# A change to a kernel

A Trainium2 kernel in raw Bass. Each change is traced through the code before it is run; then its result is given, and at the end why.

## The inputs

From the reference program:

~~~python
kernel_name = 'mk_seq_preln_d1_jaxref_r4_e9ffb5'
~~~

The reference program's inputs, by name, type and shape:

~~~text
L0_attn_x: float32 [2, 2048, 256]
L0_attn_Wq: float32 [256, 256]
L0_attn_bq: float32 [256]
L0_attn_Wk: float32 [256, 256]
L0_attn_bk: float32 [256]
L0_attn_Wv: float32 [256, 256]
L0_attn_bv: float32 [256]
L0_attn_Wo: float32 [256, 256]
L0_attn_bo: float32 [256]
L0_attn_decay_params: float32 [16, 2]
L0_attn_mix_weights: float32 [16, 2]
L0_ffn_W1: float32 [1024, 256]
L0_ffn_b1: float32 [1024]
L0_ffn_W2: float32 [256, 1024]
L0_ffn_b2: float32 [256]
~~~

## The kernel

This version passes the check below. Parts that the changes do not touch are left out, as marked.

~~~python
from contextlib import ExitStack
import concourse.bass as bass
from concourse import mybir
F32 = mybir.dt.float32
F16 = mybir.dt.float16
ALU = mybir.AluOpType
ACT = mybir.ActivationFunctionType
AX = mybir.AxisListType
P = 128
BATCH, SEQ, EMBED = 2, 2048, 256
HEADS, HEAD_DIM, DECAYS = 16, 16, 2
FF = 4 * EMBED
EC = EMBED // P
FC = FF // P
BLOCKS = SEQ // P
PAIRS = HEADS // 2
STEPS = BATCH * PAIRS
GROUP = 512
TILES = GROUP // P
GROUPS = BATCH * SEQ // GROUP
HALF = SEQ // 2
LEVELS = (1024, 512, 256, 128)
RAW = len(LEVELS)
ROWS = DECAYS * HEAD_DIM
SIDES = 2 * HEADS
STACK = 3 * ROWS
MAXROWS = 2
SCALE = 32.0
W_SCALE = 64.0
MAXUNIT = 1024.0
LN_EPS = 1e-5
Q_EPS = 1e-5
QUADS = 16
def lead(ap, n):
    p, x = ap.shape
    return ap.unsqueeze(1).broadcast_to([p, n, x])
def normalize(nc, dve, x, out, stats, mv, rstd, spare, step, sqrt_in, sqrt_out, sqrt_count, last):
# ... lines 38 to 45 left out
    dve.wait_ge(sqrt_out, sqrt_count)
    step(nc.vector.reciprocal(rstd[:], rstd[:]))
    for t in range(TILES):
        ins = nc.vector.tensor_scalar(out[:, t], x[:, t], mv[:, t, 0:1], rstd[:, t:t + 1], ALU.subtract, ALU.mult)
    last(ins)
def spread_hat(eng, scr, first, last):
    row = scr["hat_row"][first:last]
    return eng.dma_start(scr["hat"][first:last].rearrange("h p x -> p h x"),
                         row.unsqueeze(0).broadcast_to([P, last - first, 2 * P]))
def for_groups(eng, body):
    with eng.Fori(0, GROUPS // 2 - 1) as i:
        for u in range(2):
            body(2 * i + u, u, 2)
    body(GROUPS - 2, 0, 1)
    body(GROUPS - 1, 1, 0)
class PairBuilder:
    CHUNKS = 2 * (RAW + 1)
    def __init__(self, nc, scr, sb, sem):
        self.nc, self.scr = nc, scr
        self.hi = sb("hi", [P, RAW + 1, SEQ], F16)
        self.lo = sb("lo", [P, RAW + 1, SEQ], F16)
        self.qk = sb("qk", [P, SEQ])
        self.table = sb("table_in", [P, 2 * HALF])
        self.decayed = sb("decayed", [P, 2, HALF])
        self.qk_in = sem("qk_in")
        self.decayed_ready, self.hi_ready, self.lo_ready = sem("decayed_ready"), sem("hi_ready"), sem("lo_ready")
    LOADS = 6
    def load(self, sp, pair):
        half = P // 2
        tables = self.scr["table"].rearrange("(k h s) n x -> k h s n x", k=2, s=2)
        for k, name in enumerate(("q", "k")):
            rows = self.scr[name].rearrange("b m (h r) t -> (b m h) r t", r=ROWS)[pair]
            sp.dma_start(self.qk[k * half:(k + 1) * half], rows.unsqueeze(1).broadcast_to([ROWS, DECAYS, SEQ])
                         ).then_inc(self.qk_in, QUADS)
# ... lines 80 to 85 left out
    def loaded(self, builds):
        return self.LOADS * QUADS * (builds + 1)
    def at(self, c):
        return (RAW if c < 2 else (c - 2) // 2), c % 2
    def half_view(self, t, level, side):
        if level == RAW:
            return t[:, side * HALF:(side + 1) * HALF].unsqueeze(1)
        hs = LEVELS[level]
        return t.rearrange("p (r s x) -> p r s x", s=2, x=hs)[:, :, side, :]
    def factors(self, level, side):
        hs = LEVELS[level]
        part = self.table[:, 2 * HALF - hs:2 * HALF] if side == 0 else self.table[:, 0:hs]
        return lead(part, HALF // hs)
    def source(self, c):
        level, side = self.at(c)
        if level == RAW:
            return self.half_view(self.qk[:], level, side)
        return self.decayed[:, c % 2].rearrange("p (r x) -> p r x", x=LEVELS[level])
    def w_rows(self):
        return self.qk[:], self.table[:]
    def w_turned(self):
        return (self.hi[:, 0].rearrange("p (c f) -> p c f", c=EC), self.hi[:, 1].rearrange("p (c e) -> p c e", c=FC))
    def w_turns(self):
        w1t, w2t = self.w_turned()
        return [w1t[:, q // 2, q % 2 * 512:(q % 2 + 1) * 512] for q in range(4)] + \
               [w2t[:, 2 * q:2 * q + 2].rearrange("p c e -> p (c e)") for q in range(4)]
    def ternary(self):
        return self.hi[:, 2], self.hi[:, 3]
    def sums_home(self):
        home = self.lo[:].rearrange("p l x -> p (l x)").bitcast(F32)
        size = 2 * EC * GROUP
        sums = [home[:, u * size:(u + 1) * size].rearrange("p (c r x) -> p c r x", c=EC, r=2) for u in range(2)]
        return sums, home[:, 2 * size:2 * size + EC * GROUP].rearrange("p (c x) -> p c x", c=EC)
    def below(self):
        return self.hi[:, 4]
    def multiply(self, ops, c):
        level, side = self.at(c)
        ops.tensor_tensor(self.source(c), self.half_view(self.qk[:], level, side),
                          self.factors(level, side), ALU.mult).then_inc(self.decayed_ready, 1)
    def cast(self, act, c, builds):
        level, side = self.at(c)
        if level < RAW:
            act.wait_ge(self.decayed_ready, (self.CHUNKS - 2) * builds + c - 1)
        self.nc.scalar.copy(self.half_view(self.hi[:, level], level, side), self.source(c)).then_inc(self.hi_ready, 1)
    def rest(self, eng, ops, c, builds):
        level, side = self.at(c)
        eng.wait_ge(self.hi_ready, self.CHUNKS * builds + c + 1)
        ops.tensor_tensor(self.half_view(self.lo[:, level], level, side), self.source(c),
                                     self.half_view(self.hi[:, level], level, side), ALU.subtract).then_inc(self.lo_ready, 1)
def token_block(nc, a, keep, builder, scr):
    ident, wot = keep["ident"], keep["wot"]
    with ExitStack() as ctx:
        def sb(name, shape, dt=F32):
            return ctx.enter_context(nc.sbuf_tensor(name, shape, dt))
        def sem(name):
            return ctx.enter_context(nc.semaphore(name))
        wn = sb("wn", [P, 4, EC, EMBED])
        wo_turned = sb("wo_turned", [P, EC, EMBED])
        w_hi = sb("w_hi", [P, 3, EC, EMBED], F16)
        w_lo = sb("w_lo", [P, 3, EC, EMBED], F16)
        bv_all = sb("bv_all", [P, EMBED])
        qbias = sb("qbias", [P, 2])
        kbias = sb("kbias", [P, 2])
# ... lines 149 to 157 left out
        hat = sb("hat", [HEADS, 2 * P])
        x = sb("x_tokens", [P, 2, TILES, EMBED])
        xt_hi = sb("xt_hi", [P, 2, EC, GROUP], F16)
        xt_lo = sb("xt_lo", [P, 2, EC, GROUP], F16)
# ... lines 162 to 168 left out
        turn = ctx.enter_context(nc.psum_tensor("turn", [P, EC, GROUP], F32))
        v_bank = ctx.enter_context(nc.psum_tensor("v_bank", [P, 2, 512], F32))
        qk_bank = ctx.enter_context(nc.psum_tensor("qk_bank", [P, 4, GROUP], F32))
# ... lines 172 to 187 left out
        DVE_STEPS = 3
        STORES = 1 + 2 + 2
        HALF_GROUPS = GROUPS // BATCH
# ... lines 191 to 193 left out
        def _(sp):
            def load_x(g, u):
                sp.dma_start(x[:, u], x_groups[g]).then_inc(x_loaded[u], QUADS)
            def store(b, at, kb, g, u, x_after=True):
                sp.wait_ge(v_taken, 2 * g + 4)
                sp.dma_start(scr["v"][b].rearrange("h p k c -> p h k c")[:, :, bass.ds(kb, TILES)],
                             v_out[:, u]).then_inc(stored[u], QUADS)
                if x_after:
# ... lines 202 to 205 left out
                for m in range(2):
                    sp.dma_start(scr["k"][b, m, :, bass.ds(at, GROUP)], k_out[:, u, m, :]).then_inc(stored[u], QUADS)
                for m in range(2):
                    sp.dma_start(scr["q"][b, m, :, bass.ds(at, GROUP)], q_out[:, u, m, :]).then_inc(stored[u], QUADS)
            load_x(0, 0)
            for m, name in ((2, "Wv"), (1, "Wk"), (0, "Wq"), (3, "Wo")):
# ... lines 212 to 221 left out
            sp.wait_ge(tables_out, 2 * QUADS)
            spread_hat(sp, scr, 0, 2).then_inc(hat_spread, QUADS)
            for u in range(2):
                sp.wait_ge(stored[u], (HALF_GROUPS // 2 + 1) * STORES * QUADS)
# ... lines 226 to 234 left out
        def _(pool):
            steps = [0]
            def then(ins):
                steps[0] += 1
                ins.then_inc(pool_step, 1)
                pool.wait_ge(pool_step, steps[0])
# ... lines 241 to 275 left out
            pool.wait_ge(power_ready, 2)
            pool.dma_start(scr["table"], power[:]).then_inc(tables_out, QUADS)
            sides = ((0, P - 1, 2 * HALF - P + 1), (P - 1, P, 0))
            nc.gpsimd.memset(hat[:, 2 * P - 1:2 * P], 0.0)
# ... lines 280 to 287 left out
            pool.wait_ge(hat_ready, 1)
            pool.dma_start(scr["hat_row"], hat[:]).then_inc(tables_out, QUADS)
        @block.vector
        def _(dve):
            steps = [0]
            def first(ins):
                steps[0] += 1
                ins.then_inc(dve_first, 1)
                dve.wait_ge(dve_first, steps[0])
            def x_hat_of(g, u):
                taken = [0]
                def step(ins):
                    taken[0] += 1
                    ins.then_inc(dve_step, 1)
                    dve.wait_ge(dve_step, DVE_STEPS * g + taken[0])
                dve.wait_ge(x_loaded[u], QUADS * (g // 2 + 1))
                normalize(nc, dve, x[:, u], x[:, u], stats, mv, rstd, spare, step, sqrt_in, sqrt_out, g + 1,
                          lambda ins: ins.then_inc(hat_done, 1))
            def x_t_of(g, u):
                dve.wait_ge(xt_act, g + 2)
                dve.wait_ge(qk_done, 4 * g + 4)
                nc.vector.tensor_tensor(xt_lo[:, u], turn[:], xt_hi[:, u], ALU.subtract).then_inc(xt_dve, 1)
# ... lines 310 to 320 left out
            first(nc.vector.tensor_reduce(mix_hm[:], mix_h[:], AX.X, ALU.add))
            first(nc.vector.reciprocal(mix_hm[:], mix_hm[:]))
            first(nc.vector.tensor_scalar(mix_h[:], mix_h[:], mix_hm[:, 0:1], None, ALU.mult))
            first(nc.vector.tensor_scalar(mix_hat[:], mix_h[0:HEADS], 0.5, None, ALU.mult))
# ... lines 325 to 333 left out
            def product(c):
                if c == 2:
                    dve.wait_ge(builder.qk_in, builder.loaded(0))
                if c >= 4:
                    dve.wait_ge(builder.lo_ready, c - 1)
                builder.multiply(nc.vector, c)
            def rest(c):
                builder.rest(dve, nc.vector, c, 0)
# ... lines 342 to 380 left out
        def _(act):
# ... lines 382 to 384 left out
            for name, tile in (("bq", q_bias_in), ("bk", k_bias_in)):
                act.dma_start(tile[:], a[name].rearrange("(c p) -> p c", p=P),
                              allow_slow_non_contiguous=True).then_inc(small_in, QUADS)
            act.dma_start(bv_all[:], bass.AP(a["bv"].tensor, 0, [[0, P], [1, EMBED]])).then_inc(small_in, QUADS)
            for name, tile in (("bo", keep["bo_all"]), ("b2", keep["b2_all"])):
                act.dma_start(tile[:], bass.AP(a[name].tensor, 0, [[0, P], [1, EMBED]])).then_inc(later_in, QUADS)
            act.dma_start(keep["b1_col"][:], a["b1"].rearrange("(c p) -> p c", p=P),
                          allow_slow_non_contiguous=True).then_inc(later_in, QUADS)
            def root(g):
                act.wait_ge(sqrt_in, g + 1)
                nc.scalar.activation(rstd[:], rstd[:], ACT.Sqrt).then_inc(sqrt_out, 1)
            def x_t_of(g, u):
                act.wait_ge(turned, g + 2)
                act.wait_ge(qk_done, 4 * g + 4)
                nc.scalar.copy(xt_hi[:, u], turn[:]).then_inc(xt_act, 1)
# ... lines 400 to 439 left out
        def _(pe):
            def turn_x(g, u):
                pe.wait_ge(hat_done, g + 1)
                pe.wait_ge(xt_dve, g + 1)
                pe.wait_ge(xt_act, g + 1)
                for c in range(EC):
                    for t in range(TILES):
                        last = nc.tensor.transpose(turn[:, c, t * P:(t + 1) * P], x[:, u, t, c * P:(c + 1) * P], ident[:])
                last.then_inc(turned, 1)
            def turn_w(m):
                for ec in range(EC):
                    for fc in range(EC):
                        src = wo_turned if m == 3 else wn[:, m]
                        last = nc.tensor.transpose(qk_bank[:, m, (ec * EC + fc) * P:(ec * EC + fc + 1) * P],
                                                   src[:, fc, ec * P:(ec + 1) * P], ident[:])
                last.then_inc(w_turned, 1)
# ... lines 456 to 460 left out
            for m in (2, 1, 0, 3):
                if m == 3:
                    pe.wait_ge(wo_ready, 2)
                turn_w(m)
            pe.wait_ge(w_taken, 4)
            pe.wait_ge(w_lo_ready, 3)
            def body(g, u, more):
                pe.wait_ge(xt_dve, g + 2)
                pe.wait_ge(xt_act, g + 2)
                pe.wait_ge(v_taken, 2 * g + 2)
                parts = [(c, x_part, w_part) for c in range(EC)
                         for x_part, w_part in ((xt_hi, w_hi), (xt_lo, w_hi), (xt_hi, w_lo))]
                for t in range(TILES):
                    for j, (c, x_part, w_part) in enumerate(parts):
                        last = nc.tensor.matmul(v_bank[:, t // 2, (t % 2) * EMBED:(t % 2 + 1) * EMBED],
                                                x_part[:, u, c, t * P:(t + 1) * P], w_part[:, 2, c],
                                                start=(j == 0), stop=(j == len(parts) - 1), skip_group_check=True)
                    if t % 2:
                        last.then_inc(v_done, 1)
                if more >= 1:
                    turn_x(g + 1, 1 - u)
                for k, (w, m) in enumerate(((1, 0), (1, 1), (0, 0), (0, 1))):
                    if k == 0:
                        pe.wait_ge(k_taken, 2 * g + 2)
                    if k == 2:
                        pe.wait_ge(q_taken, 2 * g + 2)
                    for j, (c, x_part, w_part) in enumerate(parts):
                        last = nc.tensor.matmul(qk_bank[:, k], w_part[:, w, c, m * P:(m + 1) * P], x_part[:, u, c],
                                                start=(j == 0), stop=(j == len(parts) - 1))
                    last.then_inc(qk_done, 1)
            for_groups(pe, body)
SLOTS = BLOCKS * 2
UNIT_SLOTS = BLOCKS // 2
UNITS = 4
LEAD = UNIT_SLOTS + 4
RING = 3
ITEMS = 4
RED_SLOT, TURN_SLOT = 4, 5
RING_STEP = ITEMS * SLOTS + UNITS
AHEAD_ITEMS = ITEMS * LEAD + 1
EXPS = 2 * SLOTS
W_TURNS = 8
TOTAL_BANK = RING - 1
INVERT_SLOTS = (9, 10)
ATTN_SLOT, TOTAL_SLOT, ROOT_SLOT, Z_SLOT, SPLIT_SLOT = 22, 23, 24, 26, 27
W_SLOT = SLOTS - 5
def for_steps(body):
    for i in range(STEPS):
        body(i, i, i + 1 < STEPS)
def ring_item(slot, k):
    turns = sum(1 for s in range(min(slot, 0), max(slot, 0)) if s % UNIT_SLOTS == TURN_SLOT and s >= 1 - UNIT_SLOTS)
    return ITEMS * slot + k + (turns if slot > 0 else -turns)
def turn_item(slot, more):
    return ring_item(slot, ITEMS) if more or slot < SLOTS - LEAD else ring_item(SLOTS - LEAD, 0)
def turn_taken(slot, more, o):
    return RING_STEP * o + turn_item(slot, more) + AHEAD_ITEMS + 1
def score_parts(block, side):
    at = block * P
    parts = []
    for level, hs in enumerate(LEVELS):
        mate = (at // hs) ^ 1
        for col in range(mate * hs, (mate + 1) * hs, min(hs, 512)):
            parts.append((level, col, min(hs, 512)))
    parts.append((RAW, at, P))
    return [p for p in parts if side is None or p[1] // HALF == side]
def attention_and_ffn_block(nc, a, keep, builder, scr, out):
    ident, wot = keep["ident"], keep["wot"]
    w1t, w2t = builder.w_turned()
    PART = HEADS * GROUP // P
    with ExitStack() as ctx:
        def sb(name, shape, dt=F32):
            return ctx.enter_context(nc.sbuf_tensor(name, shape, dt))
        def sem(name):
            return ctx.enter_context(nc.semaphore(name))
        q_stack = [sb(f"q_stack{h}", [STACK + MAXROWS, 2, RAW + 1, HALF], F16) for h in range(2)]
        k_stack = [sb(f"k_stack{h}", [STACK + MAXROWS, RAW + 1, SEQ], F16) for h in range(2)]
        probs = sb("probs", [P, 4, HALF])
        diag = [sb(f"diag{h}", [P, BLOCKS, P]) for h in range(2)]
        mask = [sb(f"mask{h}", [P, P]) for h in range(2)]
        v_ones = [sb(f"v_ones{h}", [P, BLOCKS, ROWS]) for h in range(2)]
        part_max = sb("part_max", [P, 2, UNIT_SLOTS, 5])
        row_max = sb("row_max", [P, 2, UNIT_SLOTS])
        max_repeated = sb("max_repeated", [P, MAXROWS * RAW, UNIT_SLOTS])
        max_rows = sb("max_rows", [MAXROWS * RAW * UNIT_SLOTS, P], F16)
        unit = sb("unit", [P, 1])
        warm = sb("warm", [P, 1])
        ones = sb("ones", [P, P])
        abs_sum = sb("abs_sum", [P, 2])
        cut = sb("cut", [P, 2])
        neg_cut = sb("neg_cut", [P, 2])
        heads_out = sb("heads_out", [P, 2, 512])
        tile = [ctx.enter_context(nc.psum_tensor(f"tile{t}", [P, 2, 512], F32)) for t in range(2)]
        ring = ctx.enter_context(nc.psum_tensor("ring", [P, RING + 1, 512], F32))
        acc = ring[:, RING]
        sums_in, early_inv = builder.sums_home()
        heads = [sums_in[u][:, :, 0] for u in range(2)]
        inv_all = [early_inv, sb("inv_next", [P, EC, GROUP])[:]]
        x_in = diag[0][:].rearrange("p b x -> p (b x)").rearrange("p (u t e) -> p u t e", u=2, t=TILES)
        y = builder.decayed[:].rearrange("p u (t e) -> p u t e", t=TILES)
        z = sb("z", [P, TILES, EMBED])
        z_hi = sb("z_hi", [P, EC, GROUP], F16)
        z_lo = sb("z_lo", [P, EC, GROUP], F16)
        hidden = probs[:].rearrange("p b (f x) -> p (b f) x", x=GROUP)
        h_hi = diag[1][:].rearrange("p b x -> p (b x)").bitcast(F16).rearrange("p (f x) -> p f x", f=FC)
        h_lo = builder.qk[:].bitcast(F16).rearrange("p (f x) -> p f x", f=FC)
        result = builder.table[:].rearrange("p (u t e) -> p u t e", u=2, t=TILES)
        p_sums_in = sb("p_sums_in", [P, 2, 2, PART])
        p_sums = sb("p_sums", [P, PART])
        inv = sb("inv", [P, PART])
        stats = sb("stats2", [P, TILES, 6])
        mv = sb("mv2", [P, TILES, 2])
        rstd = sb("rstd2", [P, TILES])
        b2_part = sb("b2_part", [P, 2, EMBED], F16)
        b2_rest = sb("b2_rest", [P, EMBED])
        b2_rows = sb("b2_rows", [P, EMBED], F16)
        pick = sb("pick", [P, P], F16)
        attn = ring[:, 0:2].rearrange("p b (t e) -> p (b t) e", e=EMBED)
        turn = ring[:, 0:2]
        down = ring[:, 2:4].rearrange("p b (t e) -> p (b t) e", e=EMBED)
        def up(f):
            return tile[f // 2 % 2][:, f % 2]
        tile_full = sem("tile_full")
        exp_done = sem("exp_done")
        probs_used = sem("probs_used")
        ring_full = sem("ring_full")
        ring_free = sem("ring_free")
        acc_full, acc_free = sem("acc_full"), sem("acc_free")
        out_stored = [sem(f"out_stored{h}") for h in range(2)]
        blocks_seen = sem("blocks_seen")
        max_ready, max_seen = sem("max_ready"), sem("max_seen")
        repeated_ready = sem("repeated_ready")
        rows_in = sem("rows_in")
        diag_ready = sem("diag_ready")
        stack_free = [sem(f"stack_free{h}") for h in range(2)]
        raw_in = [sem(f"raw_in{h}") for h in range(2)]
        k_in = [[sem(f"k_in{h}_{x}") for x in range(2)] for h in range(2)]
        q_in = [[[sem(f"q_in{h}_{half}_{x}") for x in range(2)] for half in range(2)] for h in range(2)]
        mask_in = [sem(f"mask_in{h}") for h in range(2)]
        v_in = [sem(f"v_in{h}") for h in range(2)]
        qk_in, lo_ready = builder.qk_in, builder.lo_ready
        unit_ready, const_ready = sem("unit_ready"), sem("const_ready")
        hat_in = sem("hat_in")
        ffn_w_in, sums_ready = sem("ffn_w_in"), sem("sums_ready")
        total_ready, cuts_ready = sem("total_ready"), sem("cuts_ready")
        below_ready, ternary_ready = sem("below_ready"), sem("ternary_ready")
        w_turned, w_taken = sem("ffn_w_turned"), sem("ffn_w_taken")
        LO_ROWS = RAW * UNIT_SLOTS
        CHUNKS = builder.CHUNKS
        PART_DMAS = 3
        w_rows = builder.w_rows()
        ternary, below = builder.ternary(), builder.below()
        w_turns = builder.w_turns()
        def turn_bank(q):
            return ring[:, (TOTAL_BANK + q) % RING]
        sums_loaded = [sem(f"sums_loaded{u}") for u in range(2)]
        x_loaded = [sem(f"x_loaded2_{u}") for u in range(2)]
        stored = [sem(f"out_done{u}") for u in range(2)]
        sums_added, heads_ready, x_bias_ready = sem("sums_added"), sem("heads_ready"), sem("x_bias_ready")
        attn_done, y_ready, stats_ready, mv_ready = sem("attn_done"), sem("y_ready"), sem("stats_ready"), sem("mv_ready")
        sqrt_in, sqrt_out, rstd_ready = sem("sqrt_in2"), sem("sqrt_out2"), sem("rstd_ready")
        z_ready, turned = sem("z_ready"), sem("turned2")
        z_hi_ready, z_lo_ready = sem("z_hi_ready"), sem("z_lo_ready")
        up_done, up_taken, h_lo_ready = sem("up_done"), sem("up_taken"), sem("h_lo_ready")
        down_done, result_ready = sem("down_done"), sem("result_ready")
        p_sums_loaded = [sem(f"p_sums_loaded{u}") for u in range(2)]
        p_sums_added, inv_ready, inv_stored = sem("p_sums_added"), sem("inv_ready"), sem("inv_stored")
        inv_in = [sem(f"inv_in{u}") for u in range(2)]
        b2_step, b2_ready = sem("b2_step"), sem("b2_ready")
        LAG = 2
        x_groups = a["x"].rearrange("b s e -> (b s) e").rearrange("(g t p) e -> g p t e", t=TILES, p=P)
        out_groups = out.rearrange("b s e -> (b s) e").rearrange("(g t p) e -> g p t e", t=TILES, p=P)
        out_scr = scr["out"].rearrange("b f (c h) (r q k d) t -> k b f q c r d h t", c=EC, r=2, q=2, k=2)[0]
        p_scr = scr["out"].rearrange("b f h (r q k d) t -> k d b f q r h t", r=2, q=2, k=2)[1, 0]
        FIRST_HALF = QUADS * (1 + 2 * PAIRS)
        ALL_STEPS = QUADS * (1 + 2 * STEPS)
        def place(g):
            return g // 4, g // 2 % 2, g % 2
        block = ctx.enter_context(nc.Block())
        masks = bass.AP(scr["hat"].tensor, P - 1, [[4 * P * P, PAIRS], [2 * P * P, 2], [2 * P - 1, P], [1, P]])
        order = [("rest", 0), ("rest", 1), ("product", 2)]
        for c in range(3, CHUNKS):
            order += [("product", c), ("rest", c - 1)]
        order.append(("rest", CHUNKS - 1))
        pool_steps = (order[:5], order[5:14], order[14:], [])
        hi_slot = (0, 1, 3, 4, 6, 8, 9, 11, 13, 15)
        @block.sync
        def _(sp):
            def load_part(h, k, done, level, count, first, columns):
                row = (2 * k + h) * ROWS
                hi, lo = builder.hi, builder.lo
                for j, part in enumerate((hi, lo, hi) if k else (hi, hi, lo)):
                    src = part[row:row + ROWS, level:level + count, first:first + columns]
                    if k:
                        dst = k_stack[h][j * ROWS:(j + 1) * ROWS, level:level + count, first:first + columns]
                    elif columns == HALF:
                        dst = q_stack[h][j * ROWS:(j + 1) * ROWS, first // HALF, level:level + count, :]
                    else:
                        dst = q_stack[h][j * ROWS:(j + 1) * ROWS, :, level]
                    sp.dma_start(dst, src).then_inc(done, QUADS)
            def load_raw(h, builds):
                sp.wait_ge(lo_ready, CHUNKS * (builds - 1) + 2)
                for k in range(2):
                    load_part(h, k, raw_in[h], RAW, 1, 0, SEQ)
            def load_q(h, half, x):
                load_part(h, 0, q_in[h][half][x], 2 * x, 2, half * HALF, HALF)
            def load_k(h, x):
                load_part(h, 1, k_in[h][x], 2 * x, 2, 0, SEQ)
            def load_v(h, pair):
                sp.dma_start(v_ones[h][:], scr["v"].rearrange("b (h s) p k c -> (b h) s p k c", s=2)[pair, h]
                             ).then_inc(v_in[h], QUADS)
            def load_mask(h, pair):
                if pair >= 1:
                    sp.wait_ge(hat_in, QUADS)
                sp.dma_start(mask[h][:], masks[pair % PAIRS, h]
                             ).then_inc(mask_in[h], QUADS)
            def store_max_rows(h, half, taken):
                sp.wait_ge(ring_free, taken)
                sp.dma_start(q_stack[h][STACK:STACK + MAXROWS, half, 0:RAW],
                             max_rows[:]).then_inc(rows_in, QUADS)
            def store_out(i, u):
                sp.wait_ge(acc_free, UNITS * i + u + 2)
                h, half = u // 2, u % 2
                row = (i // PAIRS) * HEADS + i * 2 + (half * HEADS + h)
                sp.dma_start(scr["out"].rearrange("b f h r t -> (b f h) r t")[row], heads_out[:, u % 2]
                             ).then_inc(out_stored[u % 2], QUADS)
            def load_p_sums(g):
                u = g % 2
                if g >= 2:
                    sp.wait_ge(inv_ready, g - 1)
                for r in range(2):
                    sp.dma_start(p_sums_in[:, u, r], p_scr[place(g)][r].rearrange("h (j x) -> h j x", x=PART)
                                 ).then_inc(p_sums_loaded[u], QUADS)
            def load_sums(g):
                u = g % 2
                if g >= 2:
                    sp.wait_ge(attn_done, g - 1)
                for c in range(EC):
                    for r in range(2):
                        sp.dma_start(sums_in[u][:, c, r], out_scr[place(g)][c, r]).then_inc(sums_loaded[u], QUADS)
            def load_x(g):
                u = g % 2
                if g >= 2:
                    sp.wait_ge(y_ready, g - 1)
                sp.dma_start(x_in[:, u], x_groups[g]).then_inc(x_loaded[u], QUADS)
            def store_inverse(g):
                sp.wait_ge(inv_ready, g + 1)
                sp.dma_start(scr["inv"][g], inv[:]).then_inc(inv_stored, QUADS)
            def spread_inverse(g):
                u = g % 2
                if g >= 2:
                    sp.wait_ge(heads_ready, g - 1)
                sp.wait_ge(inv_stored, (g + 1) * QUADS)
                rows = scr["inv"][g].rearrange("(c h j) x -> c h (j x)", c=EC, h=HEADS // EC)
                for c in range(EC):
                    sp.dma_start(inv_all[u][:, c], rows[c].unsqueeze(0).broadcast_to([HEAD_DIM, HEADS // EC, GROUP])
                                 ).then_inc(inv_in[u], QUADS)
            def store_result(g):
                sp.wait_ge(result_ready, g + 1)
                sp.dma_start(out_groups[g], result[:, g % 2]).then_inc(stored[g % 2], QUADS)
            for x in range(2):
                load_k(0, x)
                load_q(0, 0, x)
            load_mask(0, 0)
            load_raw(0, 1)
            load_mask(1, 0)
            for x in range(2):
                load_q(0, 1, x)
            load_v(0, 0)
            load_raw(1, 1)
            for x in range(2):
                load_q(1, 0, x)
            builder.load(sp, 1)
            store_max_rows(0, 0, turn_taken(TURN_SLOT - UNIT_SLOTS, True, 0))
            def step(i, o, more):
                sp.wait_ge(stack_free[1], i + 1)
                for x in range(2):
                    load_k(1, x)
                    load_q(1, 1, x)
                sp.wait_ge(acc_free, UNITS * i + 1)
                load_v(1, i)
                if o > 0:
                    store_out(i - 1, UNITS - 1)
                store_max_rows(0, 1, turn_taken(TURN_SLOT, more, o))
                if o == 0:
                    spread_hat(sp, scr, 2, HEADS).then_inc(hat_in, QUADS)
                if o == STEPS - 1:
                    for h in range(2):
                        sp.wait_ge(out_stored[h], FIRST_HALF)
                    load_p_sums(0)
                    load_p_sums(1)
                    sp.wait_ge(lo_ready, CHUNKS * STEPS)
                    for m, (name, chunks) in enumerate((("W1", FC), ("W2", EC))):
                        sp.dma_start(w_rows[m].rearrange("p (c e) -> p c e", c=chunks),
                                     a[name].rearrange("(c p) e -> p c e", p=P)).then_inc(ffn_w_in, QUADS)
                    for h in range(2):
                        sp.wait_ge(raw_in[h], 2 * PART_DMAS * QUADS * STEPS)
                        for done in (*q_in[h][0], *q_in[h][1], *k_in[h]):
                            sp.wait_ge(done, PART_DMAS * QUADS * STEPS)
                    load_sums(0)
                    load_sums(1)
                if more:
                    sp.wait_ge(blocks_seen, SLOTS * i + BLOCKS + 1)
                    load_mask(0, i + 1)
                    load_raw(0, i + 2)
                store_out(i, 0)
                if o == STEPS - 1:
                    for g in range(2):
                        store_inverse(g)
                    for g in range(2):
                        spread_inverse(g)
                if more:
                    sp.wait_ge(lo_ready, CHUNKS * (i + 1) + 6)
                    load_q(0, 0, 0)
                store_max_rows(1, 0, turn_taken(UNIT_SLOTS + TURN_SLOT, more, o))
                if more:
                    sp.wait_ge(stack_free[0], i + 1)
                    load_k(0, 0)
                    sp.wait_ge(lo_ready, CHUNKS * (i + 2))
                    load_q(0, 0, 1)
                    load_k(0, 1)
                    for x in range(2):
                        load_q(0, 1, x)
                store_out(i, 1)
                if more:
                    load_v(0, i + 1)
                if o == STEPS - 1:
                    load_x(0)
                    load_x(1)
                store_max_rows(1, 1, turn_taken(2 * UNIT_SLOTS + TURN_SLOT, more, o))
                if o == STEPS - 1:
                    load_p_sums(2)
                    load_p_sums(3)
                if i + 2 < STEPS:
                    builder.load(sp, i + 2)
                if more:
                    sp.wait_ge(blocks_seen, SLOTS * i + 2 * BLOCKS + 1)
                    load_mask(1, i + 1)
                    load_raw(1, i + 2)
                store_out(i, 2)
                if more:
                    for x in range(2):
                        load_q(1, 0, x)
                    store_max_rows(0, 0, turn_taken(3 * UNIT_SLOTS + TURN_SLOT, more, o))
                if o == STEPS - 1:
                    load_x(2)
                    store_inverse(2)
                    spread_inverse(2)
                    store_out(i, UNITS - 1)
            for_steps(step)
            load_sums(2)
            for g in range(GROUPS):
                if g >= 1:
                    store_result(g - 1)
                if g == 0:
                    for h in range(2):
                        sp.wait_ge(out_stored[h], ALL_STEPS)
                if g + 4 < GROUPS:
                    load_p_sums(g + 4)
                if g + 3 < GROUPS:
                    store_inverse(g + 3)
                    spread_inverse(g + 3)
                    load_sums(g + 3)
                    load_x(g + 3)
                if g == 1:
                    for h in range(2):
                        sp.wait_ge(mask_in[h], QUADS * STEPS)
                        sp.wait_ge(v_in[h], QUADS * STEPS)
                    sp.wait_ge(qk_in, builder.loaded(STEPS - 1))
                    sp.wait_ge(rows_in, QUADS * UNITS * STEPS)
            store_result(GROUPS - 1)
            for u in range(2):
                sp.wait_ge(stored[u], GROUPS // 2 * QUADS)
        @block.gpsimd
        def _(pool):
            def free(c, builds):
                if c == 2:
                    pool.wait_ge(qk_in, builder.loaded(builds))
                pool.wait_ge(lo_ready, CHUNKS * builds + max(c - 1, 2))
            def diag_minus_max(h, half, count):
                pool.wait_ge(max_ready, count)
                part = diag[h][:, half * UNIT_SLOTS:(half + 1) * UNIT_SLOTS]
                nc.gpsimd.tensor_tensor(part, part, row_max[:, half].unsqueeze(2).broadcast_to([P, UNIT_SLOTS, P]),
                                        ALU.subtract).then_inc(diag_ready, 1)
            def add_out_bias(g):
                pool.wait_ge(x_loaded[g % 2], QUADS * (g // 2 + 1))
                nc.gpsimd.tensor_tensor(x_in[:, g % 2], x_in[:, g % 2], lead(keep["bo_all"][:], TILES), ALU.add
                                        ).then_inc(x_bias_ready, 1)
            def divide(g):
                u = g % 2
                pool.wait_ge(sums_loaded[u], 2 * EC * QUADS * (g // 2 + 1))
                nc.gpsimd.tensor_tensor(heads[u], sums_in[u][:, :, 0], sums_in[u][:, :, 1], ALU.add
                                        ).then_inc(sums_added, 1)
                pool.wait_ge(inv_in[u], EC * QUADS * (g // 2 + 1))
                pool.wait_ge(sums_added, g + 1)
                nc.gpsimd.tensor_tensor(heads[u], heads[u], inv_all[u], ALU.mult).then_inc(heads_ready, 1)
            def split_out_bias():
                steps = [0]
                def then(ins):
                    steps[0] += 1
                    ins.then_inc(b2_step, 1)
                    pool.wait_ge(b2_step, steps[0])
# ... lines 862 to 864 left out
                then(nc.gpsimd.tensor_copy(b2_part[:, 0], b2_all[:]))
                then(nc.gpsimd.tensor_tensor(b2_rest[:], b2_all[:], b2_part[:, 0], ALU.subtract))
                then(nc.gpsimd.tensor_copy(b2_part[:, 1], b2_rest[:]))
                for part in range(3):
                    then(nc.gpsimd.memset(pick[part * 32:part * 32 + 1], 1.0))
                then(nc.gpsimd.tensor_copy(b2_rows[0:1], b2_part[0:1, 0]))
                then(nc.gpsimd.tensor_copy(b2_rows[32:33], b2_part[32:33, 1]))
                nc.gpsimd.tensor_tensor(b2_rows[64:65], b2_rest[64:65], b2_part[64:65, 1], ALU.subtract
                                        ).then_inc(b2_ready, 1)
                pool.wait_ge(b2_ready, 1)
# ... lines 875 to 894 left out
        def _(act):
            def cast(c, builds):
                if c == 0:
                    act.wait_ge(qk_in, builder.loaded(builds))
                    for h in range(2):
                        act.wait_ge(raw_in[h], 2 * PART_DMAS * QUADS * builds)
                level, side = builder.at(c)
                if side == 0 and level in (0, 2):
                    for h in range(2):
                        for done in (q_in[h][0][level // 2], q_in[h][1][level // 2], k_in[h][level // 2]):
                            act.wait_ge(done, PART_DMAS * QUADS * builds)
                builder.cast(act, c, builds)
            def root(g):
                act.wait_ge(sqrt_in, g + 1)
                nc.scalar.activation(rstd[:], rstd[:], ACT.Sqrt).then_inc(sqrt_out, 1)
            def split_z(g):
                act.wait_ge(turned, g + 1)
                nc.scalar.copy(z_hi[:], turn[:]).then_inc(z_hi_ready, 1)
            def relu(g, f):
                bias = keep["b1_col"][:, f:f + 1]
                act.wait_ge(up_done, FC * g + f + 1)
                nc.scalar.activation(h_hi[:, f], up(f), ACT.Relu, bias=bias)
                nc.scalar.activation(hidden[:, f], up(f), ACT.Relu, bias=bias).then_inc(up_taken, 1)
# ... lines 918 to 925 left out
            def repeat_max(par, count):
                act.wait_ge(max_ready, count)
                nc.scalar.copy(max_repeated[:], row_max[:, par].unsqueeze(1).broadcast_to([P, MAXROWS * RAW, UNIT_SLOTS])
                               ).then_inc(repeated_ready, 1)
# ... lines 930 to 932 left out
            def step(i, o, more):
                def take_unit(u):
                    act.wait_ge(acc_full, UNITS * i + u + 1)
                    act.wait_ge(out_stored[u % 2], QUADS * (2 * i + u // 2 + 1))
                    nc.scalar.copy(heads_out[:, u % 2], acc[:]).then_inc(acc_free, 1)
                for s in range(SLOTS):
# ... lines 939 to 948 left out
                    for c in range(CHUNKS):
                        if more and hi_slot[c] == s:
                            cast(c, i + 1)
                    if not more and s == ROOT_SLOT:
                        root(0)
                    if not more and s == SPLIT_SLOT:
                        split_z(0)
                if o == STEPS - 1:
# ... lines 957 to 960 left out
                    relu(g, f)
                    if f == 3 and g + 1 < GROUPS:
                        root(g + 1)
                if g + 1 < GROUPS:
                    split_z(g + 1)
        @block.vector
        def _(dve):
            def ring_bank(n):
                return ring[:, n % RING]
            def max_block(slot, b, i, o=0):
                h, q = b // BLOCKS % 2, b % BLOCKS
                out = part_max[:, b // UNIT_SLOTS % 2, b % UNIT_SLOTS]
                for k in range(ITEMS):
                    n = ring_item(slot, k)
                    if q == 0 and k == ITEMS - 1:
                        dve.wait_ge(mask_in[h], QUADS * (i + 1 + b // SLOTS))
                    dve.wait_ge(ring_full, RING_STEP * o + n + AHEAD_ITEMS + 1)
                    if k < ITEMS - 1:
                        nc.vector.tensor_reduce(out[:, k:k + 1], ring_bank(n), AX.X, ALU.max).then_inc(ring_free, 1)
                        continue
                    nc.vector.tensor_reduce(out[:, 3:4], ring_bank(n)[:, 0:3 * P], AX.X,
                                            ALU.max).then_inc(blocks_seen, 1)
                    nc.vector.tensor_tensor_reduce(out=diag[h][:, q], in0=ring_bank(n)[:, 3 * P:4 * P], in1=mask[h][:],
                                                   scale=1.0, scalar=-3.0e38, op0=ALU.mult, op1=ALU.max,
                                                   accum_out=out[:, 4:5]).then_inc(ring_free, 1)
            def finish_max(par, seen, count):
                dve.wait_ge(blocks_seen, seen)
                if count is not None:
                    dve.wait_ge(diag_ready, count)
                nc.vector.tensor_reduce(row_max[:, par], part_max[:, par], AX.X, ALU.max).then_inc(max_ready, 1)
            def split_max(slot, unit_count, more=True, o=0):
                n = turn_item(slot, more)
                dve.wait_ge(ring_full, RING_STEP * o + n + AHEAD_ITEMS + 1)
                if unit_count is not None:
                    dve.wait_ge(rows_in, QUADS * unit_count)
                src = ring_bank(n)[0:MAXROWS * LO_ROWS, 0:P]
                nc.vector.tensor_scalar(max_rows[:], src, -1.0 / MAXUNIT, None, ALU.mult).then_inc(max_seen, 1)
                dve.wait_ge(max_seen, (unit_count if unit_count is not None else 0) + 1)
                nc.vector.scalar_tensor_tensor(out=max_rows[LO_ROWS:], in0=src[LO_ROWS:], scalar=-1.0 / MAXUNIT,
                                               in1=max_rows[LO_ROWS:], op0=ALU.mult,
                                               op1=ALU.subtract).then_inc(ring_free, 1)
            def invert(g):
                u = g % 2
                dve.wait_ge(p_sums_loaded[u], 2 * QUADS * (g // 2 + 1))
                if g >= 1:
                    dve.wait_ge(inv_stored, QUADS * g)
                nc.vector.tensor_tensor(p_sums[:], p_sums_in[:, u, 0], p_sums_in[:, u, 1], ALU.add).then_inc(p_sums_added, 1)
                dve.wait_ge(p_sums_added, g + 1)
                nc.vector.reciprocal(inv[:], p_sums[:]).then_inc(inv_ready, 1)
            def divide(g):
                u = g % 2
                dve.wait_ge(sums_loaded[u], 2 * EC * QUADS * (g // 2 + 1))
                nc.vector.tensor_tensor(heads[u], sums_in[u][:, :, 0], sums_in[u][:, :, 1], ALU.add
                                        ).then_inc(sums_added, 1)
                dve.wait_ge(inv_in[u], EC * QUADS * (g // 2 + 1))
                dve.wait_ge(sums_added, g + 1)
                nc.vector.tensor_tensor(heads[u], heads[u], inv_all[u], ALU.mult).then_inc(heads_ready, 1)
            def residual(g):
                dve.wait_ge(attn_done, g + 1)
                dve.wait_ge(x_bias_ready, g + 1)
                if g >= 2:
                    dve.wait_ge(result_ready, g - 1)
                nc.vector.tensor_tensor(y[:, g % 2], attn, x_in[:, g % 2], ALU.add).then_inc(y_ready, 1)
                dve.wait_ge(y_ready, g + 1)
                for t in range(TILES):
                    ins = nc.vector.bn_stats(stats[:, t], y[:, g % 2, t])
                ins.then_inc(stats_ready, 1)
            def variance(g):
                dve.wait_ge(stats_ready, g + 1)
                for t in range(TILES):
                    ins = nc.vector.bn_aggr(mv[:, t], stats[:, t])
                ins.then_inc(mv_ready, 1)
                dve.wait_ge(mv_ready, g + 1)
                nc.vector.tensor_scalar(rstd[:], mv[:, :, 1], LN_EPS, None, ALU.add).then_inc(sqrt_in, 1)
            def normal(g):
                dve.wait_ge(sqrt_out, g + 1)
                nc.vector.reciprocal(rstd[:], rstd[:]).then_inc(rstd_ready, 1)
                dve.wait_ge(rstd_ready, g + 1)
                if g >= 1:
                    dve.wait_ge(turned, g)
                for t in range(TILES):
                    ins = nc.vector.tensor_scalar(z[:, t], y[:, g % 2, t], mv[:, t, 0:1], rstd[:, t:t + 1],
                                                  ALU.subtract, ALU.mult)
                ins.then_inc(z_ready, 1)
            def rest_z(g):
                dve.wait_ge(z_hi_ready, g + 1)
                nc.vector.tensor_tensor(z_lo[:], turn, z_hi[:], ALU.subtract).then_inc(z_lo_ready, 1)
            def rest_h(g, f):
                dve.wait_ge(up_taken, FC * g + f + 1)
                nc.vector.tensor_tensor(h_lo[:, f], hidden[:, f], h_hi[:, f], ALU.subtract).then_inc(h_lo_ready, 1)
            def add_down(g):
                u = g % 2
                dve.wait_ge(down_done, g + 1)
                if g >= 2:
                    dve.wait_ge(stored[u], QUADS * (g // 2))
                nc.vector.tensor_tensor(result[:, u], down, y[:, u], ALU.add).then_inc(result_ready, 1)
            def sum_weight(m):
                dve.wait_ge(ffn_w_in, 2 * QUADS)
                nc.vector.tensor_reduce(abs_sum[:, m:m + 1], w_rows[m], AX.X, ALU.add,
                                        apply_absolute_value=True).then_inc(sums_ready, 1)
            def cut_weights():
                dve.wait_ge(total_ready, 1)
                nc.vector.tensor_scalar(cut[:], ring[:, TOTAL_BANK, 0:2], 1.0 / (FF * EMBED), Q_EPS, ALU.mult, ALU.add
                                        ).then_inc(cuts_ready, 1)
                dve.wait_ge(cuts_ready, 1)
                nc.vector.tensor_scalar(neg_cut[:], cut[:], -0.5, None, ALU.mult)
                nc.vector.tensor_scalar(cut[:], cut[:], 0.5, None, ALU.mult).then_inc(cuts_ready, 1)
            def mark_below(m):
                dve.wait_ge(cuts_ready, 2)
                if m == 1:
                    dve.wait_ge(ternary_ready, 1)
                nc.vector.tensor_scalar(below, w_rows[m], neg_cut[:, m:m + 1], None, ALU.is_lt).then_inc(below_ready, 1)
            def make_ternary(m):
                dve.wait_ge(below_ready, m + 1)
                nc.vector.scalar_tensor_tensor(out=ternary[m], in0=w_rows[m], scalar=cut[:, m:m + 1], in1=below,
                                               op0=ALU.is_gt, op1=ALU.subtract).then_inc(ternary_ready, 1)
            def take_turn(q):
                dve.wait_ge(w_turned, q + 1)
                nc.vector.tensor_copy(w_turns[q], turn_bank(q)).then_inc(w_taken, 1)
# ... lines 1080 to 1145 left out
        def _(pe):
# ... lines 1147 to 1171 left out
            def turn_max(slot, count, more=True, o=0):
                n = turn_item(slot, more)
                pe.wait_ge(ring_free, RING_STEP * o + n + AHEAD_ITEMS - RING + 1)
                pe.wait_ge(repeated_ready, count)
                nc.tensor.transpose(ring[0:MAXROWS * LO_ROWS, n % RING, 0:P],
                                    max_repeated[:].rearrange("p r b -> p (r b)"), ident[:]).then_inc(ring_full, 1)
# ... lines 1178 to 1223 left out
            def turn_z(g):
                pe.wait_ge(z_ready, g + 1)
                for c in range(EC):
                    for t in range(TILES):
                        last = nc.tensor.transpose(turn[:, c, t * P:(t + 1) * P], z[:, t, c * P:(c + 1) * P], ident[:])
                last.then_inc(turned, 1)
# ... lines 1230 to 1243 left out
            def down_bias(g):
                if g == 0:
                    pe.wait_ge(b2_ready, 1)
                    pe.wait_ge(w_taken, W_TURNS)
                    pe.wait_ge(acc_free, UNITS * STEPS + 1)
                else:
                    pe.wait_ge(result_ready, g)
                for t in range(TILES):
                    nc.tensor.matmul(down[:, t], pick[:], b2_rows[:], start=(t % 2 == 0), stop=False,
                                     skip_group_check=True)
            def down_product(g, f):
                pe.wait_ge(h_lo_ready, FC * g + f + 1)
                for part in (h_hi, h_lo):
                    for t in range(TILES):
                        last = nc.tensor.matmul(down[:, t], part[:, f, t * P:(t + 1) * P], w2t[:, f], start=False,
                                                stop=(f == FC - 1 and part is h_lo), skip_group_check=True)
                if f == FC - 1:
                    last.then_inc(down_done, 1)
            def total_weights():
                pe.wait_ge(sums_ready, 2)
                nc.tensor.matmul(ring[:, TOTAL_BANK, 0:2], ones[:], abs_sum[:], start=True, stop=True).then_inc(total_ready, 1)
# ... lines 1265 to 1288 left out
            def step(i, o, more):
                for s in range(SLOTS):
# ... lines 1291 to 1314 left out
                    if s % UNIT_SLOTS == TURN_SLOT and (more or s + UNIT_SLOTS < SLOTS):
                        turn_max(s, UNITS * i + s // UNIT_SLOTS + 2, more, o)
                    if not more and s == ATTN_SLOT:
                        attn_product(0)
                    if not more and s == TOTAL_SLOT:
                        total_weights()
                    if not more and s == Z_SLOT:
                        turn_z(0)
                    if not more and s >= W_SLOT and s < W_SLOT + W_TURNS // 2:
# ... lines 1324 to 1340 left out
INPUTS = {"x": "L0_attn_x", "Wq": "L0_attn_Wq", "bq": "L0_attn_bq", "Wk": "L0_attn_Wk", "bk": "L0_attn_bk",
# ... lines 1342 to 1344 left out
def build(nc, a, out):
    scr = {
        "inv": nc.dram_tensor("inv_scratch", [GROUPS, P, HEADS * GROUP // P], F32).ap(),
        "q": nc.dram_tensor("q_scratch", [BATCH, 2, P, SEQ], F32).ap(),
        "k": nc.dram_tensor("k_scratch", [BATCH, 2, P, SEQ], F32).ap(),
        "v": nc.dram_tensor("v_scratch", [BATCH, HEADS, P, BLOCKS, ROWS], F32).ap(),
        "table": nc.dram_tensor("table_scratch", [SIDES, DECAYS, 2 * HALF], F32).ap(),
        "hat_row": nc.dram_tensor("hat_row_scratch", [HEADS, 2 * P], F32).ap(),
        "hat": nc.dram_tensor("hat_scratch", [HEADS, P, 2 * P], F32).ap(),
        "out": nc.dram_tensor("out_scratch", [BATCH, 2, HEADS, P, GROUP], F32).ap(),
    }
    with ExitStack() as ctx:
        def sb(name, shape, dt=F32):
            return ctx.enter_context(nc.sbuf_tensor(name, shape, dt))
        keep = {"ident": sb("ident", [P, P]), "ident16": sb("ident16", [P, P], F16),
                "wot": sb("wot", [P, EC, EMBED]), "bo_all": sb("bo_all", [P, EMBED]), "b2_all": sb("b2_all", [P, EMBED]),
                "b1_col": sb("b1_col", [P, FC])}
        with ExitStack() as scores:
            builder = PairBuilder(nc, scr, lambda name, shape, dt=F32: scores.enter_context(nc.sbuf_tensor(name, shape, dt)),
                                  lambda name: scores.enter_context(nc.semaphore(name)))
            token_block(nc, a, keep, builder, scr)
            attention_and_ffn_block(nc, a, keep, builder, scr, out)
def kernel(**inputs):
    import numpy as np
# ... lines 1369 to 1372 left out
    for short, name in INPUTS.items():
        array = np.ascontiguousarray(inputs[name])
        arrays[f"in_{short}"] = array
        a[short] = nc.dram_tensor(f"in_{short}", array.shape, mybir.dt.from_np(array.dtype), kind="ExternalInput").ap()
    out = nc.dram_tensor("out", (BATCH, SEQ, EMBED), F32, kind="ExternalOutput").ap()
# ... lines 1378 to 1381 left out
~~~

## The check

Each version is built for the chip and then run in the instruction-level simulator with its race detector on. The run must end, and the outputs must be finite and agree with the reference within bounds. A version can fail by a data race, a semaphore race, a deadlock, NaN or inf, wrong values, a read of memory that it has not written, or a refusal by the build. The simulator fills memory that was never written with NaN and refuses most reads of bytes that still belong to an earlier tile.

## Change 1, to the kernel above

~~~diff
--- before.py
+++ after.py
@@ -502,7 +502,7 @@
 W_TURNS = 8
 TOTAL_BANK = RING - 1
 INVERT_SLOTS = (9, 10)
-ATTN_SLOT, TOTAL_SLOT, ROOT_SLOT, Z_SLOT, SPLIT_SLOT = 22, 23, 24, 26, 27
+ATTN_SLOT, TOTAL_SLOT, ROOT_SLOT, Z_SLOT, SPLIT_SLOT = 22, 23, 24, 25, 26
 W_SLOT = SLOTS - 5
 def for_steps(body):
     for i in range(STEPS):
@@ -566,12 +566,12 @@
         result = builder.table[:].rearrange("p (u t e) -> p u t e", u=2, t=TILES)
         p_sums_in = sb("p_sums_in", [P, 2, 2, PART])
         p_sums = sb("p_sums", [P, PART])
-        inv = sb("inv", [P, PART])
+        inv = sb("inv", [P, 2, PART])
         stats = sb("stats2", [P, TILES, 6])
         mv = sb("mv2", [P, TILES, 2])
         rstd = sb("rstd2", [P, TILES])
         b2_part = sb("b2_part", [P, 2, EMBED], F16)
-        b2_rest = sb("b2_rest", [P, EMBED])
+        b2_rest = builder.decayed[:, 0, 0:EMBED]
         b2_rows = sb("b2_rows", [P, EMBED], F16)
         pick = sb("pick", [P, P], F16)
         attn = ring[:, 0:2].rearrange("p b (t e) -> p (b t) e", e=EMBED)
@@ -704,7 +704,7 @@
                 sp.dma_start(x_in[:, u], x_groups[g]).then_inc(x_loaded[u], QUADS)
             def store_inverse(g):
                 sp.wait_ge(inv_ready, g + 1)
-                sp.dma_start(scr["inv"][g], inv[:]).then_inc(inv_stored, QUADS)
+                sp.dma_start(scr["inv"][g], inv[:, g % 2]).then_inc(inv_stored, QUADS)
             def spread_inverse(g):
                 u = g % 2
                 if g >= 2:
@@ -802,12 +802,12 @@
                         load_q(1, 0, x)
                     store_max_rows(0, 0, turn_taken(3 * UNIT_SLOTS + TURN_SLOT, more, o))
                 if o == STEPS - 1:
+                    load_sums(2)
                     load_x(2)
                     store_inverse(2)
                     spread_inverse(2)
                     store_out(i, UNITS - 1)
             for_steps(step)
-            load_sums(2)
             for g in range(GROUPS):
                 if g >= 1:
                     store_result(g - 1)
@@ -1002,11 +1002,11 @@
             def invert(g):
                 u = g % 2
                 dve.wait_ge(p_sums_loaded[u], 2 * QUADS * (g // 2 + 1))
-                if g >= 1:
-                    dve.wait_ge(inv_stored, QUADS * g)
+                if g >= 2:
+                    dve.wait_ge(inv_stored, QUADS * (g - 1))
                 nc.vector.tensor_tensor(p_sums[:], p_sums_in[:, u, 0], p_sums_in[:, u, 1], ALU.add).then_inc(p_sums_added, 1)
                 dve.wait_ge(p_sums_added, g + 1)
-                nc.vector.reciprocal(inv[:], p_sums[:]).then_inc(inv_ready, 1)
+                nc.vector.reciprocal(inv[:, u], p_sums[:]).then_inc(inv_ready, 1)
             def divide(g):
                 u = g % 2
                 dve.wait_ge(sums_loaded[u], 2 * EC * QUADS * (g // 2 + 1))
~~~

### Trace

1. The hunks in order.
 - `Z_SLOT, SPLIT_SLOT` go from 26, 27 to 25, 26: `turn_z(0)` on PE and `split_z(0)` on ACT in the last step.
 - `inv` becomes `[P, 2, PART]`, two buffers.
 - `b2_rest` becomes `builder.decayed[:, 0, 0:EMBED]`, an alias of the buffer that also holds `y`.
 - `store_inverse(g)` reads `inv[:, g % 2]`.
 - `load_sums(2)` moves ahead of `load_x(2)` in the last step.
 - `invert(g)` waits `inv_stored` at `QUADS * (g - 1)` from g = 2 only, and writes `inv[:, u]`.

2. Slots. `turn_z(0)` waits `z_ready` 1, which comes from `normal(0)`, which waits `sqrt_out` 1 from `root(0)` at ACT slot 24. `residual(0)` read `attn` in ring banks 0 and 1 before that chain, so the transposes into `ring[:, 0:2]` follow the read. `split_z(0)` at ACT slot 26 waits `turned` 1 from PE slot 25. `W_SLOT` is 32 - 5 = 27, still later. The DVE slots of `normal` and `rest_z` are in left-out lines of `step`, so a cycle through them cannot be excluded on the page; the printed waits show none.

3. Space and shapes. `PART` is 16 * 512 / 128 = 64, so `inv` grows by 256 bytes per partition, and 1024 bytes of `b2_rest` go away. `inv[:, u]` is [128, 64], matching `p_sums[:]` and `scr["inv"][g]`. Operands are fp32 in SBUF for VectorE and DMA, which is legal.

4. Does `b2_rest` collide with `decayed`? Writers of `decayed[:, 0]` are `builder.multiply` for even chunks, and `residual(g)` for even g, first `residual(0)`, through `y[:, 0]`. Pool writes `b2_rest` in `split_out_bias` and reads it twice, the last read feeding `b2_rows[64:65]`, followed by `pool.wait_ge(b2_ready, 1)`. If the call precedes `add_out_bias(0)` on Pool, `residual(0)` is ordered behind it by `dve.wait_ge(x_bias_ready, g + 1)`. Where the call stands relative to the last chunk build is left out. This place stays undecided. Name and dtype hold: [128, 256] fp32, and `b2_rest[:]` works on a view.

5. The moved `load_sums(2)`. It waits `attn_done` 1. The following `load_x(2)` already waits `y_ready` 1, and `residual(0)` waits `attn_done` 1 first, so no wait is added that the same SP stretch did not have. Its source is `place(2)` = (0, 1, 0), batch 0; `FIRST_HALF` = 16 * 17 was awaited on both `out_stored` semaphores earlier, one initial increment plus two per step for eight steps. Its target `sums_in[0]` was read by the attention product of group 0, which `attn_done` 1 covers. On `sums_loaded[0]`, group 0's four DMAs were fully awaited at 64 by `divide(0)` before `attn_done` 1 could rise, so their increments do not mix with group 2's. That move is sound.

6. Writes to `inv` by hand. `invert(0)`: no wait on `inv_stored`, writes `inv[:, 0]`, `inv_ready` 1. `invert(1)`: formerly waited `inv_stored` 16; now none, writes `inv[:, 1]`, `inv_ready` 2. `invert(2)`: waits 16, meant to say store 0 has read `inv[:, 0]`. `invert(3)`: waits 32.
 `p_sums` is overwritten by `invert(1)` after the reciprocal of `invert(0)` reads it, both on VectorE, a write after a read; between the two `max_block` waits `ring_full` for a PE item issued behind a later `ring_free` of VectorE, and DVE's next op starts only behind the pipeline drain, so this one is not the concern.

7. What serialised the stores before? SP runs, in the last step, `store_inverse(0)`, `store_inverse(1)`, `spread_inverse(0)`, `spread_inverse(1)`. Store 1 waits `inv_ready` 2. Before the change `inv_ready` 2 implied that VectorE had seen `inv_stored` 16, so store 0 had completed before store 1 was issued. With the wait gone, `inv_ready` 2 needs only `p_sums_loaded[1]` at 32 and `p_sums_added` 2. Both p-sums loads were issued earlier by SP together. Nothing on that path involves store 0's completion.

8. Can both stores then be in flight? Yes: `store_inverse(1)` issues as soon as `inv_ready` is 2, and its DMA adds to the same `inv_stored`. Next `spread_inverse(0)` does `sp.wait_ge(inv_stored, (g + 1) * QUADS)` = 16. The semaphore can reach 16 as, say, 10 increments of store 0 and 6 of store 1. The Trainium skill's DMA page states this case: a completion increment is up to 16 separate engine increments, and two DMAs in flight on one semaphore let a wait for the earlier pass before it has landed. It also says that completion is not FIFO per issuing engine, so SP's issue order closes nothing.

9. Consequences. `spread_inverse(0)` may read `scr["inv"][0]` before store 0 has landed. `invert(2)`'s wait at 16 has the same ambiguity when store 0 is late, and it would overwrite `inv[:, 0]` while store 0 reads it. `spread_inverse(1)` waits 32, the full total of both, so it is exact.

10. Later trips. Store 2 is issued after `spread_inverse(1)` waited 32, and `spread_inverse(2)` waits 48 before store 3 can be issued. In the final loop each `store_inverse(g + 3)` is followed by `spread_inverse(g + 3)`, which awaits the full total. So from group 2 on only one store is in flight on SP; the middle and last groups, for example g = 7 with 128, have unambiguous totals. The fault is confined to the first pair.

11. Could an unseen wait order store 0 before `invert(1)`? The printed waits on `inv_stored` are in `spread_inverse` and `invert` only. A left-out wait between slots 9 and 10, on VectorE or reaching it through another engine, would be needed; nothing suggests one.

12. Weighing. The shared `inv_stored` with two stores in flight is structural: store 1's increments are unordered against the wait for 16 on every schedule. The DRAM row read before it has landed is its consequence, and a detector could name that as a data race, but the ambiguous wait comes first. The `b2_rest` alias is a lesser, undecided risk. The forecast is a semaphore race on `inv_stored` at `spread_inverse(0)`.

Verdict before the run: it fails with a semaphore race (chance of passing: 8 in 100).

### Result

The version failed with a semaphore race.

~~~text
SemaphoreRace: SP (I-2445) waits for semaphore $215 inv_stored >= 16, which can be met by SP (I-2441) (incremented it to 16) and also by SP (I-2443) (incremented it to 32): on hardware the wait may pass after either.
~~~

## Trying a fix

Step 8 of the trace found this fault. The wait for `inv_stored >= 16` (I-2445) is `spread_inverse(0)`; I-2441 and I-2443 are stores 0 and 1. A repair must order store 1 after store 0's increments; `store_inverse` can do so without giving up either `inv` buffer.

~~~diff
--- before.py
+++ after.py
@@ -705,4 +705,6 @@
             def store_inverse(g):
                 sp.wait_ge(inv_ready, g + 1)
+                if g >= 1:
+                    sp.wait_ge(inv_stored, QUADS * g)
                 sp.dma_start(scr["inv"][g], inv[:, g % 2]).then_inc(inv_stored, QUADS)
             def spread_inverse(g):
~~~

Every store now starts after all earlier stores have raised the count to `QUADS * g`, so no later increment can stand in for an earlier one, in `spread_inverse` or in `invert`. The new wait needs only stores already issued, so it adds no cycle, and VectorE still fills the second buffer without waiting for store 0. The main risk left is a fault hidden so far: `b2_rest` shares `decayed`, and its call on Pool is left out. Chance of passing: 77 in 100.

The patched version passed the check.

The run confirms that the ambiguous wait is gone and that no second fault showed; the patched version was not run on a chip. The patch cures the fault: each wait now counts only stores that nothing later can stand in for. It gives up the overlap of stores 0 and 1, while `invert(1)` still fills its half without awaiting store 0. From group 2 on, the `spread_inverse` waits already met the new wait. The sentence "A repair must order store 1 after store 0's increments" is too strict: a completion semaphore for each half of `inv`, with the waits counted per half, would also remove the ambiguity and let stores 0 and 1 overlap.

## Why change 1 failed

The message names the wait that two stores can meet. The rule behind it is on the Trainium skill's DMA page: a completion increment is up to 16 separate engine increments, and two DMAs in flight on one semaphore can meet a wait for the earlier total. Before the change the wait at `QUADS * g` in `invert(1)` kept the stores apart. By that page a chip is harmed too: `spread_inverse(0)` may read `scr["inv"][0]` before it lands (not run).

The trace in hindsight. The forecast before the first run was right. Step 7 decided it by finding the order that the old wait in `invert(1)` gave, and step 8 applied it to the wait for 16. Step 6 has a false clause, harmless to the verdict: "DVE's next op starts only behind the pipeline drain"; the Trainium skill's VectorE page says a next op that is not held starts earlier. Step 9 is false about `invert(2)`: it first waits for `p_sums_loaded[0]` at 64, which needs `load_p_sums(2)`, and SP issues that load only after `spread_inverse(1)` has waited for 32, so both stores have completed before `invert(2)` tests for 16 or writes `inv[:, 0]`. The verdict does not need that clause. The doubts of steps 2 and 4 rested on left-out lines. The patched version kept both the slots and the `b2_rest` alias and passed, which clears them for the check only. Step 5's 64 and `FIRST_HALF` of 272 recount correctly.

To carry over. When a buffer is doubled and the wait that guarded its single copy is relaxed, check whether that wait also kept two DMAs on one completion semaphore from being in flight together, and whether a wait for the earlier total is then ambiguous.
